# A change to a kernel

A Trainium2 kernel in raw Bass. Each change is traced through the code before it is run; then its result is given, and at the end why.

## The inputs

The reference program's inputs, by name, type and shape:

~~~text
L0_attn_x: float32 [2, 2048, 512]
L0_attn_CQ_w: float32 [128, 512]
L0_attn_CQ_b: float32 [128]
L0_attn_CQC_w: float32 [0, 128]
L0_attn_CQC_b: float32 [0]
L0_attn_CQR_w: float32 [128, 512]
L0_attn_CQR_b: float32 [128]
L0_attn_CKV_w: float32 [128, 512]
L0_attn_CKV_b: float32 [128]
L0_attn_CKR_w: float32 [128, 512]
L0_attn_CKR_b: float32 [128]
L0_attn_CKC_w: float32 [0, 128]
L0_attn_CKC_b: float32 [0]
L0_attn_CV_w: float32 [128, 128]
L0_attn_CV_b: float32 [128]
L0_attn_OUT_w: float32 [512, 128]
L0_attn_OUT_b: float32 [512]
L0_ffn_gate_w: float32 [8, 512]
L0_ffn_w1: float32 [8, 512, 352]
L0_ffn_w2: float32 [8, 352, 512]
L0_ffn_w3: float32 [8, 512, 352]
L0_ffn_sw1: float32 [512, 352]
L0_ffn_sw2: float32 [352, 512]
L0_ffn_sw3: float32 [512, 352]
~~~

## The kernel

This version passes the check below. Parts that the changes do not touch are left out, as marked.

~~~python
import numpy as np
import concourse.bass as bass
from concourse import mybir
from contextlib import ExitStack
B, S, D = 2, 2048, 512
T = B * S
C = 128
NH, HD = 8, 16
E, H = 8, 352
TOP_K, ROUTED_SCALE = 2, 2.5
P = 128
DC = D // P
NT = T // P
TB = S // P
CH = 512
NCH = T // CH
CT = CH // P
QC = S // CH
HC = -(-H // P)
HP = HC * P
HL = H - (HC - 1) * P
G = 4
NG = NH // G
VW = 32
NB = TOP_K * T // P + E - 1
TERMS = [(0, 0), (0, 1), (1, 0), (1, 1), (0, 2), (2, 0)]
KR = len(TERMS) * HD
KM = KR + 3
EPS = 1e-5
NEG = -1e30
fp32, bf16, fp16, i32 = mybir.dt.float32, mybir.dt.bfloat16, mybir.dt.float16, mybir.dt.int32
ALU = mybir.AluOpType
ACT = mybir.ActivationFunctionType
AX = mybir.AxisListType
CONST = {}
# ... lines 36 to 40 left out
CONST_W = _at
CB = {n: (i * P, (i + 1) * P) for i, n in enumerate(("ident", "mask", "mask_t", "before", "ones"))}
def constants():
# ... lines 44 to 48 left out
    put("rev8", np.tile(E - np.arange(E), NT)[None])
    put("iota_be", np.repeat(np.arange(NB), E)[None])
    put("token", np.tile(np.arange(NT) * P, TOP_K)[None] + np.arange(P)[:, None] - T)
# ... lines 52 to 67 left out
    rope = np.stack([np.cos(f), sin], 1).astype(np.float32)
    return c, cb, rope
def run_steps(eng, count, body, u=2):
    for k in range(u):
        body(k, k)
    with eng.Fori(1, count // u - 1) as m:
        for q in range(u):
            body(m * u + q, 2 * u + q)
    for k in range(u * (count // u - 1), count):
        body(k, k)
# ... lines 78 to 104 left out
    def emit(w, item, side):
        plan.append(item)
        done[side] += w
        while due and due[0][0] <= done["a"] + done["b"]:
            plan.append(due.pop(0)[1])
    def later(distance, item):
        due.append((done["a"] + done["b"] + distance, item))
        due.sort(key=lambda x: x[0])
    at = 0
# ... lines 114 to 126 left out
def program(nc, io):
    ctx = ExitStack()
    with ctx:
        sb = lambda name, shape, dt=fp32: ctx.enter_context(nc.sbuf_tensor(name, shape, dt))
        sem = lambda name: ctx.enter_context(nc.semaphore(name))
        dram = lambda name, shape, dt=fp32: nc.dram_tensor(name, shape, dt, kind="Internal").ap()
# ... lines 133 to 138 left out
        cf = lambda n: const[:, CONST[n][0]:CONST[n][1]]
# ... lines 140 to 151 left out
        cursor = [0]
        def carve(words, dt=fp32):
            a = arena[:, cursor[0]:cursor[0] + words]
            cursor[0] += words
            assert cursor[0] <= sh_at
            return a if dt is fp32 else a.bitcast(dt)
        rope = carve(2 * S).rearrange("p (a n) -> p a n", a=2)
        x_in = [carve(CT * D).rearrange("p (t n) -> p t n", t=CT) for _ in range(2)]
        xn_t = [carve(DC * CH).rearrange("p (c n) -> p c n", c=DC) for _ in range(2)]
        gel = [carve(CH) for _ in range(3)]
        rot = [carve(CH) for _ in range(2)]
        rest = carve(CH)
        parts = [carve(2 * 3 * CH // 2, bf16).rearrange("p (a b n) -> p a b n", a=2, b=3) for _ in range(2)]
        v_out = [carve(CT * NH * VW).rearrange("p (t h w) -> p t h w", t=CT, h=NH) for _ in range(2)]
        w_in = carve(3 * D).rearrange("p (a n) -> p a n", a=3)
        w_t = carve(3 * D).rearrange("p (a c n) -> p a c n", a=3, c=DC)
        cv_w, cv_t = carve(C), carve(C)
        out_w = carve(DC * C).rearrange("p (c n) -> p c n", c=DC)
        gate_w = carve(D)
        constb_in = carve(5 * P)
        stack = lambda: carve(G * S // 2, bf16).rearrange("p (j n) -> p j n", j=G)
        beside = cursor[0]
        stack_q, stack_k = [stack()], [stack()]
        cursor[0] = 0
        for _ in range(1, NG):
            stack_q.append(stack())
            stack_k.append(stack())
        v_sb = [carve(TB * G * VW).rearrange("p (t j w) -> p t j w", t=TB, j=G) for _ in range(NG)]
        PS = 2 * G
        probs = carve(PS * CH).rearrange("p (s n) -> p s n", s=PS)
        o_sb = [carve(CH) for _ in range(2)]
        n_sb = [carve(CH) for _ in range(2)]
        inv_den = carve(CH)
        m_raw = carve(2 * 2 * G * CT).rearrange("p (a u i j) -> p a u i j", a=2, u=2, j=G)
        m_neg, m_rest = (carve(G * CT).rearrange("p (i j) -> p i j", j=G) for _ in range(2))
        m_parts = [carve(3 * G * CT // 2, bf16) for _ in range(2)]
        m_rows = [carve(CH // 2, bf16) for _ in range(2)]
        assert cursor[0] <= beside
        b_proj = sb("b_proj", [P, 3])
        b_v = sb("b_v", [P, C])
        stats = sb("stats", [P, CT, 6])
        mv = sb("mv", [P, CT, 2])
        rstd, var, newton = (sb(n, [P, CT]) for n in ("rstd", "var", "newton"))
        N_NORM = 14
# ... lines 196 to 204 left out
        weight = sb("weight", [P, TOP_K * NT])
        slot_i = sb("slot_i", [P, TOP_K * NT], i32)
        idx_i = sb("idx_i", [P, NB], i32)
        cur_i = sb("cur_i", [P, 2], i32)
        cur_s = sb("cur_s", [P, 2], i32)
        eid_i = sb("eid_i", [1, NB], i32)
        sel_b = sb("sel_b", [P, NT * E], bf16)
        oh_row = sb("oh_row", [P, 2, P])
        oh_blk = sb("oh_blk", [P, 2, 2, NB])
        token_rel = sb("token_rel", [P, TOP_K * NT])
        w_slot = sb("w_slot", [P, NB])
        per_e = sb("per_e", [P, 5 * E])
        per_ei = sb("per_ei", [P, E], i32)
        per_s = sb("per_s", [P, 6 * NT])
        slot_f = sb("slot_f", [P, 3, TOP_K * NT])
        slot_t = sb("slot_t", [P, TOP_K * NT], i32)
        eid_f = sb("eid_f", [1, NB])
        psum = ctx.enter_context(nc.psum_tensor("psum", [P, 8, 512], fp32))
        m_bank = psum[0:3 * G, 7, 0:CH // 2].bitcast(bf16)
        s_c = sem("constants_loaded")
        s_cb = sem("bfloat16_constants_ready")
        s_pw = sem("projection_weights_loaded")
        N_PW = 12
        s_wt, s_wte = sem("weights_transposed"), sem("weights_t_ready")
        s_x = [sem(f"x_loaded_{i}") for i in range(2)]
        s_ln = sem("ln_chain")
        s_xn = sem("xn_ready")
        s_xt, s_xte = sem("xn_transposed"), sem("xn_t_ready")
        s_pc, s_pq, s_pk = sem("kv_projected"), sem("q_projected"), sem("k_projected")
        s_gc = sem("kv_gelu_ready")
        s_vp = sem("v_projected")
        s_half = sem("rope_halves_ready")
        s_rope = sem("rope_ready")
        s_gel = sem("qk_gelu_ready")
        s_split = sem("split_chain")
        s_parts = sem("parts_ready")
        s_vout = sem("v_ready")
        s_vpad = sem("v_pad_set")
        s_pst = [sem(f"parts_stored_{i}") for i in range(2)]
        s_kone = sem("k_ones_set")
        s_stack = [sem(f"stacks_loaded_{g}") for g in range(NG)]
        N_STACK = 2 * len(TERMS)
# ... lines 247 to 259 left out
        def pipe(tag):
            names = ("xg_ready", "xt", "xte", "up", "silu", "a", "at", "ate", "dn", "ye", "rows_0", "rows_1",
                     "stored_0", "stored_1")
            return {x: sem(f"{tag}_{x}") for x in names}
# ... lines 264 to 272 left out
        s_oh, s_ohp = sem("one_hot_ready"), sem("one_hot_used")
# ... lines 274 to 276 left out
        NS = len(chunks)
        n_a, n_b, n_pv = (sum(x[0] == w for x in plan) for w in ("A", "B", "PV"))
        misc = [x[:2] for x in plan if x[0] in ("TR", "OT")]
        N_MISC = len(misc)
# ... lines 281 to 283 left out
        used = lambda n, k: 8 * (n - k % 2)
        w1_rows, w3_rows, w2_rows = (io[w].rearrange("e r n -> (e r) n") for w in ("w1", "w3", "w2"))
        used4 = lambda n, k: 4 * (n - k % 4)
        def wait_apart(eng, s, value):
            value = value if isinstance(value, int) else eng.to_reg(value)
            eng.wait_ge(s_c, 32)
            eng.wait_ge(s, value)
        block = ctx.enter_context(nc.Block())
        @block.sync
        def _(sp):
            sp.dma_start(const[:, :], io["const"]).then_inc(s_c, 16)
            sp.dma_start(constb_in, io["constb"]).then_inc(s_c, 16)
            for a, n in enumerate(("wq", "wk", "wc")):
                sp.dma_start(w_in[:, a, :], io[n]).then_inc(s_pw, 16)
            sp.dma_start(cv_w, io["wv"]).then_inc(s_pw, 16)
            sp.dma_start(out_w, io["wo"].rearrange("(c p) n -> p c n", p=P)).then_inc(s_pw, 16)
            sp.dma_start(gate_w[0:E, :], io["gate"]).then_inc(s_pw, 16)
            for a, n in enumerate(("bq", "bk", "bc")):
                sp.dma_start(b_proj[:, a:a + 1], io[n].rearrange("(p a) -> p a", a=1)).then_inc(s_pw, 16)
            sp.dma_start(b_v[:, :], io["bv"].rearrange("(a n) -> a n", a=1).broadcast_to([P, C])).then_inc(s_pw, 16)
            sp.dma_start(out_b[:, :], io["bo"].rearrange("(a n) -> a n", a=1).broadcast_to([P, D])).then_inc(s_pw, 16)
            sp.dma_start(rope, io["rope"]).then_inc(s_pw, 16)
            def load_x(n, k):
                if k >= 2:
                    sp.wait_ge(s_xt, n - 1)
                sp.dma_start(x_in[k % 2], x_chunk[bass.ds(n, 1)].rearrange("a p t d -> p (a t) d")).then_inc(s_x[k % 2], 16)
            def load_stacks(b, g):
                for which, stack in enumerate((stack_q[g], stack_k[g])):
                    for r, term in enumerate(TERMS):
                        src = qk_parts[which, term[which], g * G * HD:(g + 1) * G * HD, b * S:(b + 1) * S]
                        sp.dma_start(stack[r * HD:(r + 1) * HD, :, :],
                                     src.rearrange("(j d) n -> d j n", j=G)).then_inc(s_stack[g], 16)
            def load_values(b):
                for g in range(NG):
                    sp.dma_start(v_sb[g].rearrange("p t j w -> p t (j w)"),
                                 v_tiles[:, b * TB:(b + 1) * TB, g * G * VW:(g + 1) * G * VW]).then_inc(s_vld, 16)
            def projections(n, k):
                if k < NCH - 2:
                    load_x(n + 2, k + 2)
                if k == NCH - 2:
                    for i in range(2):
                        sp.wait_ge(s_pst[i], 16 * 3 * (NCH - 2) // 2)
                    load_stacks(0, 0)
                sp.wait_ge(s_vout, n + 1)
                sp.dma_start(v_tiles[:, bass.ds(n * CT, CT)],
                             v_out[k % 2].rearrange("p t h w -> p t (h w)")).then_inc(s_pst[k % 2], 16)
                sp.wait_ge(s_parts, 2 * n + 2)
                for a in range(2):
                    sp.dma_start(qk_parts[a][:, :, bass.ds(n * CH, CH)].rearrange("b p n -> p b n"),
                                 parts[k % 2][:, a]).then_inc(s_pst[k % 2], 16)
            load_x(0, 0)
            load_x(1, 1)
            sp.dma_start(sh13[:, :, 0:H], io["sw1"].rearrange("(c p) n -> p c n", p=P)).then_inc(s_sw, 16)
            sp.dma_start(sh13[:, :, H + E:], io["sw3"].rearrange("(c p) n -> p c n", p=P)).then_inc(s_sw, 16)
            sp.dma_start(sh2[:, 0:HC - 1, :], io["sw2"][0:(HC - 1) * P].rearrange("(c p) n -> p c n", p=P)).then_inc(s_sw, 16)
            sp.dma_start(sh2[0:HL, HC - 1, :], io["sw2"][(HC - 1) * P:]).then_inc(s_sw, 16)
            run_steps(sp, NCH, projections)
            for i in range(2):
                sp.wait_ge(s_pst[i], 16 * 3 * NCH // 2)
            for k in range(3):
                sp.dma_start(x1[:, k, :], rows(io["x"], k)).then_inc(s_xr[k], 16)
            for b in range(B):
                load_stacks(b, 1)
                load_values(b)
                for item in plan:
                    if item[0] == "TR":
                        _, n, g, c = item
                        sp.wait_ge(s_me, b * N_MISC + misc.index(("TR", n)) + 1)
                        sp.dma_start(stack_q[g][KR:KM, :, c * CH:(c + 1) * CH],
                                     m_rows[n % 2][0:3 * G, :]).then_inc(s_mld[n % 2], 16)
                    if item[0] == "OT":
                        _, n, g, c = item
# ... lines 356 to 365 left out
            def load_attn(n, k):
                if k >= 2:
                    sp.wait_ge(s_op, n - 1)
                sp.dma_start(attn_cur[:, k % 2, :], attn_cols[:, bass.ds(n * P, P)]).then_inc(s_ac[k % 2], 16)
            def load_row(n, k):
                if k >= 4:
                    sp.wait_ge(sh["ye"], n - 3)
                sp.dma_start(x1[:, k % 4, :], rows(io["x"], n)).then_inc(s_xr[k % 4], 16)
            def store_xn2(n, k):
                sp.wait_ge(sh["xg_ready"], n + 1)
                sp.dma_start(rows(xn2_rows, n), xg[:, k % 2, :]).then_inc(s_xns[k % 2], 16)
            def store_y(ss, dst, n, k):
                sp.wait_ge(ss["ye"], n + 1)
                sp.dma_start(rows(dst, n), y_sb[:, k % 2, :]).then_inc(ss[f"stored_{k % 2}"], 16)
            def load_expert(n):
                u13 = arena[:, bass.ds(n * (W13 * E // NT), W13)].rearrange("p (c n) -> p c n", c=DC)
                u2 = arena[:, bass.ds(n * (W2 * E // NT) + E * W13, W2)].rearrange("p (c n) -> p c n", c=HC)
                d, h = D * E // NT, H * E // NT
                sp.dma_start(u13[:, :, 0:H], w1_rows[bass.ds(n * d, D), :].rearrange("(c p) n -> p c n", p=P)).then_inc(s_w, 16)
                sp.dma_start(u13[:, :, H:], w3_rows[bass.ds(n * d, D), :].rearrange("(c p) n -> p c n", p=P)).then_inc(s_w, 16)
                sp.dma_start(u2[:, 0:HC - 1, :],
                             w2_rows[bass.ds(n * h, (HC - 1) * P), :].rearrange("(c p) n -> p c n", p=P)).then_inc(s_w, 16)
                sp.dma_start(u2[0:HL, HC - 1, :], w2_rows[bass.ds(n * h + (HC - 1) * P, HL), :]).then_inc(s_w, 16)
            def shared(n, k):
                if k < NT - 3:
                    load_attn(n + 3, k + 3)
                if k < NT - 2:
                    store_xn2(n + 2, k + 2)
                if k >= 1:
                    store_y(sh, io["out"], n - 1, k - 1)
                if k < NT - 3:
                    load_row(n + 3, k + 3)
                if k % 4 == 0:
                    load_expert(n)
# ... lines 400 to 402 left out
            store_xn2(0, 0)
            store_xn2(1, 1)
            run_steps(sp, NT, shared, 4)
            store_y(sh, io["out"], NT - 1, NT - 1)
        @block.gpsimd
        def _(pool):
            nc.gpsimd.memset(act_sb[:, :, H:], 0.0).then_inc(s_zero, 1)
            for i in range(2):
                nc.gpsimd.memset(v_out[i][:, :, :, HD + 1:], 0.0).then_inc(s_vpad, 1)
                nc.gpsimd.memset(v_out[i][:, :, :, HD:HD + 1], 1.0).then_inc(s_vpad, 1)
            nc.gpsimd.memset(y_sb[:, 0, :], 0.0).then_inc(s_zero_y, 1)
            pool.wait_ge(s_zero_y, 1)
            for rows_of in (xn2_rows, io["out"]):
                pool.dma_start(rows_of[T:T + P, :], y_sb[:, 0, :]).then_inc(s_spare, 16)
            for i in range(2):
                pool.wait_ge(s_pst[i], 16 * 3 * NCH // 2)
            for g in range(NG):
                nc.gpsimd.memset(stack_k[g][KR:KM], 1.0).then_inc(s_kone, 1)
            pool.wait_ge(s_idx, 1)
            pool.wait_ge(s_spare, 32)
            for i in range(2):
                pool.wait_ge(s_xns[i], 16 * NT // 2)
            def gather(n, k):
                if k >= 2:
                    pool.wait_ge(ro["xt"], n - 1)
                nc.gpsimd.tensor_copy(cur_i[:, k % 2:k % 2 + 1], idx_i[:, bass.ds(n, 1)]).then_inc(s_cur, 1)
                wait_apart(pool, s_cur, n + 1)
                nc.gpsimd.indirect_dma_start(
                    out=xg[:, k % 2, :], out_offset=None, in_=xn2_rows[:, :],
                    in_offset=bass.IndirectOffsetOnAxis(ap=cur_i[:, k % 2:k % 2 + 1], axis=0),
                ).then_inc(ro[f"rows_{k % 2}"], 16)
            def scatter(n, k):
                pool.wait_ge(ro["ye"], n + 1)
                if k >= 1:
                    pool.wait_ge(ro[f"stored_{(k - 1) % 2}"], used(n - 1, k - 1) + 16)
                nc.gpsimd.tensor_copy(cur_s[:, k % 2:k % 2 + 1], idx_i[:, bass.ds(n, 1)]).then_inc(s_curs, 1)
                wait_apart(pool, s_curs, n + 1)
                nc.gpsimd.indirect_dma_start(
                    out=io["out"][:, :], out_offset=bass.IndirectOffsetOnAxis(ap=cur_s[:, k % 2:k % 2 + 1], axis=0),
                    in_=y_sb[:, k % 2, :], in_offset=None, compute_op=ALU.add,
                ).then_inc(ro[f"stored_{k % 2}"], 16)
            def routed(n, k):
                if k < NB - 2:
                    gather(n + 2, k + 2)
                if k >= 2:
                    scatter(n - 2, k - 2)
            gather(0, 0)
            gather(1, 1)
            for i in range(2):
                pool.wait_ge(sh[f"stored_{i}"], 16 * NT // 2)
            run_steps(pool, NB, routed)
            scatter(NB - 2, NB - 2)
            scatter(NB - 1, NB - 1)
            for i in range(2):
                pool.wait_ge(ro[f"stored_{i}"], 16 * ((NB + 1 - i) // 2))
        @block.scalar
        def _(act):
            act.wait_ge(s_pw, 16 * N_PW)
            for a in range(3):
                act.wait_ge(s_wt, a + 1)
                nc.scalar.copy(w_t[:, a, :, :], psum[:, a, :].rearrange("p (c n) -> p c n", c=DC)).then_inc(s_wte, 1)
            act.wait_ge(s_wt, 4)
            nc.scalar.copy(out_wt[:, :], psum[:, 3, :]).then_inc(s_wte, 1)
            act.wait_ge(s_wt, 6)
            nc.scalar.copy(cv_t, psum[:, 4, 0:C]).then_inc(s_wte, 1)
            nc.scalar.copy(sh13[:, :, H:H + E], psum[:, 4, C:C + DC * E].rearrange("p (c n) -> p c n", c=DC)).then_inc(s_wte, 1)
            def xt_copy(n, k):
                act.wait_ge(s_xt, n + 1)
                if k >= 2:
                    act.wait_ge(s_pk, n - 1)
                for c in range(DC):
                    i = nc.scalar.copy(xn_t[k % 2][:, c, :], psum[:, c, :])
                i.then_inc(s_xte, 1)
            def projections(n, k):
                act.wait_ge(s_pc, n + 1)
                if k >= 1:
                    act.wait_ge(s_vp, n)
                nc.scalar.activation(gel[2], psum[:, 6, :], ACT.Gelu, bias=b_proj[:, 2:3]).then_inc(s_gc, 1)
                if k < NCH - 1:
                    xt_copy(n + 1, k + 1)
                for a in range(2):
                    act.wait_ge(s_rope, 2 * n + a + 1)
                    if k >= 1:
                        act.wait_ge(s_parts, 2 * n - 1 + a)
                    nc.scalar.activation(gel[a], rot[a], ACT.Gelu).then_inc(s_gel, 1)
            xt_copy(0, 0)
            run_steps(act, NCH, projections)
            with act.Fori(0, B) as b:
                at_b = at_pv = 0
                for item in plan:
                    if item[0] == "B":
                        _, n, g, c, kt, j = item
                        d = max(kt - c * CT, 0)
                        act.wait_ge(s_b, b * n_b + at_b + 1)
                        if at_b >= PS:
                            act.wait_ge(s_pv, b * n_pv + at_b // G - 1)
                        nc.scalar.activation(probs[:, at_b % PS, d * P:], psum[:, 4 + at_b % 2, 0:CH - d * P], ACT.Exp,
                                             scale=float(HD) ** -0.5).then_inc(s_e, 1)
# ... lines 501 to 503 left out
                    if item[0] == "OC":
                        n = item[1]
                        act.wait_ge(s_pv, b * n_pv + at_pv)
                        if n >= 2:
                            act.wait_ge(s_att, b * NS + n - 1)
                        nc.scalar.copy(o_sb[n % 2], psum[:, 6, :]).then_inc(s_oe, 1)
                act.wait_ge(s_pv, (b + 1) * n_pv)
                act.wait_ge(s_att, (b + 1) * NS)
            def experts(ss, count, u):
                def xt_copy(n, k):
                    act.wait_ge(ss["xt"], n + 1)
                    if k >= 2:
                        act.wait_ge(ss["up"], n - 1)
                    nc.scalar.copy(xg_t[:, k % 2], psum[:, 0, :].rearrange("p (c n) -> p c n", c=DC)).then_inc(ss["xte"], 1)
                def at_copy(n, k):
                    act.wait_ge(ss["at"], n + 1)
                    if k >= 2:
                        act.wait_ge(ss["dn"], n - 1)
                    nc.scalar.copy(act_t[:, k % 2], psum[:, 5, 0:HP].rearrange("p (c n) -> p c n", c=HC)).then_inc(ss["ate"], 1)
                def step(n, k):
                    if k < count - 1:
                        xt_copy(n + 1, k + 1)
                    if k >= 1:
                        at_copy(n - 1, k - 1)
                    act.wait_ge(ss["up"], n + 1)
                    if k >= 1:
                        act.wait_ge(ss["a"], n)
                    nc.scalar.activation(silu[:, :], psum[:, 1 + k % 2, 0:H], ACT.Silu).then_inc(ss["silu"], 1)
                xt_copy(0, 0)
                run_steps(act, count, step, u)
                at_copy(count - 1, count - 1)
# ... lines 535 to 539 left out
        def _(pe):
            pe.wait_ge(s_c, 32)
            pe.wait_ge(s_pw, 16 * N_PW)
            for a in range(3):
                for c in range(DC):
# ... lines 545 to 548 left out
            i.then_inc(s_wt, 1)
            nc.tensor.transpose(psum[:, 4, 0:C], cv_w, ident).then_inc(s_wt, 1)
            for c in range(DC):
                i = nc.tensor.transpose(psum[:, 4, C + c * E:C + (c + 1) * E], gate_w[0:E, c * P:(c + 1) * P], ident[0:E, 0:E])
            i.then_inc(s_wt, 1)
            def transposes(n, k):
                pe.wait_ge(s_xn, n + 1)
                if k >= 1:
                    pe.wait_ge(s_xte, n)
                for c in range(DC):
                    for t in range(CT):
                        i = nc.tensor.transpose(psum[:, c, t * P:(t + 1) * P], x_in[k % 2][:, t, c * P:(c + 1) * P], ident)
                i.then_inc(s_xt, 1)
            def projections(n, k):
                pe.wait_ge(s_xte, n + 1)
                for which, bank, done in ((2, 6, s_pc), (0, 4, s_pq), (1, 5, s_pk)):
                    if k >= 1 and which == 2:
                        pe.wait_ge(s_gc, n)
                    elif k >= 1:
                        pe.wait_ge(s_rope, 2 * n - 1 + which)
                    for c in range(DC):
                        i = nc.tensor.matmul(psum[:, bank, :], w_t[:, which, c, :], xn_t[k % 2][:, c, :],
# ... lines 571 to 575 left out
                if k >= 1:
                    pe.wait_ge(s_vout, n)
                for t in range(CT):
                    i = nc.tensor.matmul(psum[:, 7, t * P:(t + 1) * P], gel[2][:, t * P:(t + 1) * P], cv_t, start=True, stop=True)
                i.then_inc(s_vp, 1)
            pe.wait_ge(s_wte, 6)
            transposes(0, 0)
            run_steps(pe, NCH, projections)
            pe.wait_ge(s_kone, NG)
            pe.wait_ge(s_cb, 1)
            pe.wait_ge(s_vout, NCH)
            pe.wait_ge(s_rope, 2 * NCH)
            with pe.Fori(0, B) as b:
                at_a = at_b = at_pv = at_m = 0
                for item in plan:
                    if item[0] == "A":
                        _, n, g, c, i, j, u = item
                        if i == j == u == 0:
# ... lines 594 to 605 left out
                                ins = nc.tensor.matmul(psum[:, bank, w - P:w], identb, cbf("mask"), start=False, stop=True)
                            bank += 1
                        ins.then_inc(s_a, 1)
                        at_a += 1
                    if item[0] == "B":
                        _, n, g, c, kt, j = item
                        if kt == j == 0:
                            pe.wait_ge(s_mld[n % 2], b * (16 * NS // 2) + 16 * (n // 2 + 1))
                        d = max(kt - c * CT, 0)
                        if at_b >= 2:
                            pe.wait_ge(s_e, b * n_b + at_b - 1)
                        bank = 4 + at_b % 2
                        diagonal = kt >= c * CT
# ... lines 619 to 624 left out
                    if item[0] == "PV":
# ... lines 626 to 630 left out
                        if at_pv == 0:
                            pe.wait_ge(s_vld, (b + 1) * (16 * NG))
                        pe.wait_ge(s_e, b * n_b + (at_pv + 1) * G)
                        for j in range(G):
                            ins = nc.tensor.matmul(psum[VW * j:VW * (j + 1), 6, d * P:], v_sb[g][:, kt, j, :],
                                                   probs[:, (at_pv * G + j) % PS, d * P:], start=kt == 0, stop=kt == last)
                        ins.then_inc(s_pv, 1)
                        at_pv += 1
                    if item[0] in ("TR", "OT"):
                        n = item[1]
                        if at_m >= 1:
                            pe.wait_ge(s_me, b * N_MISC + at_m)
                        at_m += 1
                    if item[0] == "TR":
                        pe.wait_ge(s_np, b * NS + n + 1)
                        for i in range(CT):
                            ins = nc.tensor.transpose(m_bank[:, i * P:(i + 1) * P], m_parts[n % 2][:, i * 3 * G:(i + 1) * 3 * G], identb)
                        ins.then_inc(s_m, 1)
                    if item[0] == "OT":
                        pe.wait_ge(s_oe, b * NS + n + 1)
                        nc.tensor.matmul(psum[:, 7, :], cf("den"), o_sb[n % 2], start=True, stop=True).then_inc(s_m, 1)
                pe.wait_ge(s_ar, (b + 1) * n_a)
                pe.wait_ge(s_e, (b + 1) * n_b)
                pe.wait_ge(s_oe, (b + 1) * NS)
                pe.wait_ge(s_me, (b + 1) * N_MISC)
            def experts(ss, count, shared, u):
                def front(n, k):
                    pe.wait_ge(s_ac[k % 2], used(n, k) + 16)
                    if k >= 1:
                        pe.wait_ge(s_x1, n)
                    nc.tensor.matmul(psum[:, 7, :], attn_cur[:, k % 2, :], out_wt[:, :], start=True, stop=True).then_inc(s_op, 1)
                def xt(n, k):
                    if shared:
                        pe.wait_ge(ss["xg_ready"], n + 1)
                    else:
                        pe.wait_ge(ss[f"rows_{k % 2}"], used(n, k) + 16)
                    if k >= 1:
                        pe.wait_ge(ss["xte"], n)
                    for c in range(DC):
                        i = nc.tensor.transpose(psum[:, 0, c * P:(c + 1) * P], xg[:, k % 2, c * P:(c + 1) * P], ident)
                    i.then_inc(ss["xt"], 1)
                def at(n, k):
                    pe.wait_ge(ss["a"], n + 1)
                    if k >= 1:
                        pe.wait_ge(ss["ate"], n)
                    for c in range(HC):
                        i = nc.tensor.transpose(psum[:, 5, c * P:(c + 1) * P], act_sb[:, k % 2, c * P:(c + 1) * P], ident)
                    i.then_inc(ss["at"], 1)
# ... lines 679 to 693 left out
                def down(n, k, e):
                    pe.wait_ge(ss["ate"], n + 1)
                    if k >= 1:
                        pe.wait_ge(ss["ye"], n)
                    for c in range(HC):
                        r = P if c < HC - 1 else HL
                        rhs = sh2[0:r, c, :] if shared else w2[0:r, bass.ds(e, 1), c, :].rearrange("p a n -> p (a n)")
                        i = nc.tensor.matmul(psum[:, 6, :], act_t[0:r, k % 2, c, :], rhs, start=c == 0, stop=c == HC - 1)
                    i.then_inc(ss["dn"], 1)
                def expert(n):
                    return None if shared else pe.value_load(eid_i[0:1, bass.ds(n, 1)], min_val=0, max_val=E - 1)
                def step(n, k):
                    if shared and k < count - 2:
                        front(n + 2, k + 2)
                    if k < count - 1:
                        xt(n + 1, k + 1)
                    if k >= 1:
                        at(n - 1, k - 1)
                    up(n, k, expert(n))
                    if k >= 1:
                        down(n - 1, k - 1, expert(n - 1))
# ... lines 715 to 722 left out
            experts(sh, NT, True, 4)
            pe.wait_ge(s_sel, 1)
            nc.tensor.matmul(psum[:, 7, 0:NT * E], cbf("before"), sel_b[:, :], start=True, stop=True)
            nc.tensor.matmul(psum[:, 7, NT * E:], cbf("ones"), sel_b[:, :], start=True, stop=True).then_inc(s_cnt, 1)
            def one_hot(n, k):
                pe.wait_ge(s_oh, n + 1)
                nc.tensor.matmul(psum[:, 0, 0:2 * NB], oh_row[:, k % 2, :], oh_blk[:, k % 2].rearrange("p a n -> p (a n)"),
                                 start=isinstance(n, int) and n == 0, stop=k == TOP_K * NT - 1).then_inc(s_ohp, 1)
            run_steps(pe, TOP_K * NT, one_hot)
            pe.wait_ge(s_idx, 1)
            pe.wait_ge(s_w, 16 * 4 * E)
            experts(ro, NB, False, 2)
        @block.vector
        def _(dve):
            def link(ins, s, value):
                ins.then_inc(s, 1)
                dve.wait_ge(s, value)
            def norm_stats(tiles, s, at):
                for t, x in enumerate(tiles):
# ... lines 742 to 756 left out
            def norm(n, k):
                dve.wait_ge(s_x[k % 2], used(n, k) + 16)
                if k >= 1:
                    dve.wait_ge(s_xn, n)
                norm_stats([x_in[k % 2][:, t, :] for t in range(CT)], s_ln, N_NORM * n)
                for t in range(CT):
                    i = nc.vector.tensor_scalar(x_in[k % 2][:, t, :], x_in[k % 2][:, t, :], mv[:, t, 0:1], rstd[:, t:t + 1],
                                                ALU.subtract, ALU.mult)
                i.then_inc(s_xn, 1)
            def projections(n, k):
# ... lines 767 to 769 left out
                half = C // 2
                for a, (bank, done) in enumerate(((4, s_pq), (5, s_pk))):
                    dve.wait_ge(done, n + 1)
                    if a == 1:
                        dve.wait_ge(s_rope, 2 * n + 1)
                    elif k >= 1:
                        dve.wait_ge(s_parts, 2 * n)
                    if k >= 1:
                        dve.wait_ge(s_gel, 2 * n - 1 + a)
                    nc.vector.scalar_tensor_tensor(rot[a], psum[:, bank, :], b_proj[:, a:a + 1], rope[:, 0, at], ALU.add, ALU.mult)
                    nc.vector.scalar_tensor_tensor(rest[0:half, :], psum[half:C, bank, :], b_proj[half:C, a:a + 1],
                                                   rope[half:C, 1, at], ALU.add, ALU.mult)
                    link(nc.vector.scalar_tensor_tensor(rest[half:C, :], psum[0:half, bank, :], b_proj[0:half, a:a + 1],
                                                        rope[0:half, 1, at], ALU.add, ALU.mult), s_half, 2 * n + a + 1)
                    nc.vector.tensor_tensor(rot[a], rot[a], rest, ALU.add).then_inc(s_rope, 1)
                dve.wait_ge(s_vp, n + 1)
                if k >= 2:
                    dve.wait_ge(s_pst[k % 2], 3 * used(n, k))
                for t in range(CT):
                    i = nc.vector.tensor_tensor(v_out[k % 2][:, t, :, 0:HD],
                                                psum[:, 7, t * P:(t + 1) * P].rearrange("p (h w) -> p h w", h=NH),
                                                b_v[:, :].rearrange("p (h w) -> p h w", h=NH), ALU.add)
                i.then_inc(s_vout, 1)
                for a in range(2):
                    dve.wait_ge(s_gel, 2 * n + a + 1)
                    if a == 0:
                        dve.wait_ge(s_rope, 2 * n + 2)
                    else:
                        dve.wait_ge(s_parts, 2 * n + 1)
                    pt = parts[k % 2]
                    link(nc.vector.tensor_copy(pt[:, a, 0, :], gel[a]), s_split, 6 * n + 3 * a + 1)
                    link(nc.vector.tensor_tensor(rest, gel[a], pt[:, a, 0, :], ALU.subtract), s_split, 6 * n + 3 * a + 2)
                    link(nc.vector.tensor_copy(pt[:, a, 1, :], rest), s_split, 6 * n + 3 * a + 3)
                    nc.vector.tensor_tensor(pt[:, a, 2, :], rest, pt[:, a, 1, :], ALU.subtract).then_inc(s_parts, 1)
            dve.wait_ge(s_c, 32)
            nc.vector.tensor_copy(constb[:, :], constb_in).then_inc(s_cb, 1)
            dve.wait_ge(s_pw, 16 * N_PW)
            dve.wait_ge(s_vpad, 4)
            norm(0, 0)
            run_steps(dve, NCH, projections)
            for i in range(2):
                dve.wait_ge(s_pst[i], 16 * 3 * NCH // 2)
            with dve.Fori(0, B) as b:
                at_a = at_m = links = 0
                n_links = 4 * NS
                for item in plan:
                    if item[0] == "A":
                        _, n, g, c, i, j, u = item
# ... lines 818 to 820 left out
                        src = psum[:, bank:bank + 2, :].rearrange("p a n -> p (a n)")[:, 0:w]
                        nc.vector.tensor_reduce(m_raw[:, n % 2, u, i, j:j + 1], src, AX.X, ALU.max).then_inc(s_ar, 1)
                        at_a += 1
                    if item[0] == "NP":
# ... lines 825 to 835 left out
                        link(nc.vector.tensor_copy(mp[:, 1], m_rest), s_npc, at + 4)
                        nc.vector.tensor_tensor(mp[:, 2], m_rest, mp[:, 1], ALU.subtract).then_inc(s_np, 1)
                        links += 4
                    if item[0] in ("TR", "OT"):
                        n = item[1]
                        dve.wait_ge(s_m, b * N_MISC + at_m + 1)
                        at_m += 1
                    if item[0] == "TR":
                        if n >= 2:
                            dve.wait_ge(s_mld[n % 2], b * (16 * NS // 2) + 16 * (n // 2))
                        nc.vector.tensor_copy(m_rows[n % 2][0:3 * G, :], m_bank).then_inc(s_me, 1)
                    if item[0] == "OT":
                        if n >= 1:
                            dve.wait_ge(s_att, b * NS + n)
                        link(nc.vector.reciprocal(inv_den, psum[:, 7, :]), s_me, b * N_MISC + at_m)
                        if n >= 2:
                            dve.wait_ge(s_ast[n % 2], b * (16 * G * NS // 2) + 16 * G * (n // 2))
                        nc.vector.tensor_tensor(n_sb[n % 2], o_sb[n % 2], inv_den, ALU.mult).then_inc(s_att, 1)
                dve.wait_ge(s_att, (b + 1) * NS)
                for i in range(2):
# ... lines 856 to 859 left out
            def experts(ss, count, shared, u):
                def front(n, k):
                    row = x1[:, k % 4, :]
                    dve.wait_ge(s_op, n + 1)
                    dve.wait_ge(s_xr[k % 4], used4(n, k) + 16)
                    link(nc.vector.tensor_tensor(row, row, psum[:, 7, :], ALU.add), s_x1, n + 1)
                    link(nc.vector.tensor_tensor(row, row, out_b[:, :], ALU.add), s_fl, (N_NORM + 1) * n + 1)
                    norm_stats([row], s_fl, (N_NORM + 1) * n + 1)
                    if k >= 2:
                        dve.wait_ge(ss["xt"], n - 1)
                        dve.wait_ge(s_xns[k % 2], used(n, k))
                    nc.vector.tensor_scalar(xg[:, k % 2, :], row, mv[:, 0, 0:1], rstd[:, 0:1],
                                            ALU.subtract, ALU.mult).then_inc(ss["xg_ready"], 1)
                def gated(n, k):
                    dve.wait_ge(ss["silu"], n + 1)
                    if k >= 2:
                        dve.wait_ge(ss["at"], n - 1)
                    nc.vector.tensor_tensor(act_sb[:, k % 2, 0:H], psum[:, 3 + k % 2, 0:H], silu[:, :], ALU.mult).then_inc(ss["a"], 1)
                    if shared:
                        nc.vector.tensor_copy(logits[:, bass.ds(n, 1), :].rearrange("p a e -> p (a e)"),
                                              psum[:, 1 + k % 2, H:H + E]).then_inc(s_lg, 1)
                def y(n, k):
                    dve.wait_ge(ss["dn"], n + 1)
                    if k >= 2:
                        dve.wait_ge(ss[f"stored_{k % 2}"], used(n, k))
                    if shared:
                        i = nc.vector.tensor_tensor(y_sb[:, k % 2, :], x1[:, k % 4, :], psum[:, 6, :], ALU.add)
                    else:
                        i = nc.vector.tensor_scalar(y_sb[:, k % 2, :], psum[:, 6, :], w_slot[:, bass.ds(n, 1)], None, ALU.mult)
                    i.then_inc(ss["ye"], 1)
                def step(n, k):
                    if shared and k < count - 2:
                        front(n + 2, k + 2)
                    gated(n, k)
                    if k >= 1:
                        y(n - 1, k - 1)
                if shared:
                    front(0, 0)
                    front(1, 1)
                run_steps(dve, count, step, u)
                y(count - 1, count - 1)
# ... lines 901 to 904 left out
            def step(ins):
                r_at[0] += 1
                link(ins, s_r, r_at[0])
# ... lines 908 to 958 left out
                                         cf("iota_be")[0:1, :].rearrange("p (b e) -> p b e", e=E), ALU.is_le))
            step(nc.vector.tensor_reduce(eid_f[:, :], be, AX.X, ALU.add))
            step(nc.vector.tensor_scalar(eid_i[:, :], eid_f[:, :], float(E - 1), None, ALU.min))
            def one_hot(n, k):
                if k >= 2:
                    dve.wait_ge(s_ohp, n - 1)
                col = bass.ds(n, 1)
                nc.vector.tensor_scalar(oh_row[:, k % 2, :], cf("iota_p"), slot_f[:, 1, col], None, ALU.is_equal)
                nc.vector.tensor_scalar(oh_blk[:, k % 2, 0, :], cf("iota_b"), slot_f[:, 2, col], token_rel[:, col],
                                        ALU.is_equal, ALU.mult)
                nc.vector.tensor_scalar(oh_blk[:, k % 2, 1, :], cf("iota_b"), slot_f[:, 2, col], weight[:, col],
                                        ALU.is_equal, ALU.mult).then_inc(s_oh, 1)
            run_steps(dve, TOP_K * NT, one_hot)
            dve.wait_ge(s_ohp, TOP_K * NT)
            nc.vector.tensor_copy(w_slot[:, :], psum[:, 0, NB:2 * NB])
            nc.vector.tensor_scalar(idx_i[:, :], psum[:, 0, 0:NB], cf("spare_row"), None, ALU.add).then_inc(s_idx, 1)
            experts(ro, NB, False, 2)
_INS = {"L0_attn_x": "x", "L0_attn_CQR_w": "wq", "L0_attn_CQR_b": "bq", "L0_attn_CKR_w": "wk", "L0_attn_CKR_b": "bk",
        "L0_attn_CKV_w": "wc", "L0_attn_CKV_b": "bc", "L0_attn_CV_w": "wv", "L0_attn_CV_b": "bv", "L0_attn_OUT_w": "wo",
        "L0_attn_OUT_b": "bo", "L0_ffn_gate_w": "gate", "L0_ffn_w1": "w1", "L0_ffn_w2": "w2", "L0_ffn_w3": "w3",
        "L0_ffn_sw1": "sw1", "L0_ffn_sw2": "sw2", "L0_ffn_sw3": "sw3"}
def kernel(**inputs):
    import concourse.bacc as bacc
    from concourse.bass_utils import run_bass_kernel_spmd
    nc = bacc.Bacc("TRN2", target_bir_lowering=False, num_devices=1)
    arrays = {short: np.ascontiguousarray(inputs[name]) for name, short in _INS.items()}
    arrays["x"] = arrays["x"].reshape(T, D)
    arrays["const"], arrays["constb"], arrays["rope"] = constants()
    io = {n: nc.dram_tensor(f"in_{n}", a.shape, mybir.dt.from_np(a.dtype), kind="ExternalInput").ap() for n, a in arrays.items()}
    io["out"] = nc.dram_tensor("out_rows", [T + P, D], fp32, kind="ExternalOutput").ap()
    program(nc, io)
    r = run_bass_kernel_spmd(nc, [{f"in_{n}": a for n, a in arrays.items()}], core_ids=[0])
    return r.results[0]["out_rows"][0:T].reshape(B, S, D)
~~~

## The check

Each version is built for the chip and then run in the instruction-level simulator with its race detector on. The run must end, and the outputs must be finite and agree with the reference within bounds. A version can fail by a data race, a semaphore race, a deadlock, NaN or inf, wrong values, a read of memory that it has not written, or a refusal by the build. The simulator fills memory that was never written with NaN and refuses most reads of bytes that still belong to an earlier tile.

## Change 1, to the kernel above

~~~diff
--- before.py
+++ after.py
@@ -160,7 +160,7 @@
         xn_t = [carve(DC * CH).rearrange("p (c n) -> p c n", c=DC) for _ in range(2)]
         gel = [carve(CH) for _ in range(3)]
         rot = [carve(CH) for _ in range(2)]
-        rest = carve(CH)
+        rest, rest_k = carve(CH), carve(CH)
         parts = [carve(2 * 3 * CH // 2, bf16).rearrange("p (a b n) -> p a b n", a=2, b=3) for _ in range(2)]
         v_out = [carve(CT * NH * VW).rearrange("p (t h w) -> p t h w", t=CT, h=NH) for _ in range(2)]
         w_in = carve(3 * D).rearrange("p (a n) -> p a n", a=3)
@@ -168,10 +168,14 @@
         cv_w, cv_t = carve(C), carve(C)
         out_w = carve(DC * C).rearrange("p (c n) -> p c n", c=DC)
         gate_w = carve(D)
-        constb_in = carve(5 * P)
+        constb_in = xn_t[1].rearrange("p c n -> p (c n)")[:, 0:5 * P]
         stack = lambda: carve(G * S // 2, bf16).rearrange("p (j n) -> p j n", j=G)
         beside = cursor[0]
         stack_q, stack_k = [stack()], [stack()]
+        m_raw = carve(2 * 2 * G * CT).rearrange("p (a u i j) -> p a u i j", a=2, u=2, j=G)
+        m_neg, m_rest = (carve(G * CT).rearrange("p (i j) -> p i j", j=G) for _ in range(2))
+        m_parts = [carve(3 * G * CT // 2, bf16) for _ in range(2)]
+        m_rows = [carve(CH // 2, bf16) for _ in range(2)]
         cursor[0] = 0
         for _ in range(1, NG):
             stack_q.append(stack())
@@ -182,10 +186,6 @@
         o_sb = [carve(CH) for _ in range(2)]
         n_sb = [carve(CH) for _ in range(2)]
         inv_den = carve(CH)
-        m_raw = carve(2 * 2 * G * CT).rearrange("p (a u i j) -> p a u i j", a=2, u=2, j=G)
-        m_neg, m_rest = (carve(G * CT).rearrange("p (i j) -> p i j", j=G) for _ in range(2))
-        m_parts = [carve(3 * G * CT // 2, bf16) for _ in range(2)]
-        m_rows = [carve(CH // 2, bf16) for _ in range(2)]
         assert cursor[0] <= beside
         b_proj = sb("b_proj", [P, 3])
         b_v = sb("b_v", [P, C])
@@ -209,8 +209,9 @@
         cur_s = sb("cur_s", [P, 2], i32)
         eid_i = sb("eid_i", [1, NB], i32)
         sel_b = sb("sel_b", [P, NT * E], bf16)
-        oh_row = sb("oh_row", [P, 2, P])
-        oh_blk = sb("oh_blk", [P, 2, 2, NB])
+        GR = 4
+        oh_row = sb("oh_row", [P, 2, GR, P])
+        oh_blk = sb("oh_blk", [P, 2, GR, 2, NB])
         token_rel = sb("token_rel", [P, TOP_K * NT])
         w_slot = sb("w_slot", [P, NB])
         per_e = sb("per_e", [P, 5 * E])
@@ -224,7 +225,8 @@
         s_c = sem("constants_loaded")
         s_cb = sem("bfloat16_constants_ready")
         s_pw = sem("projection_weights_loaded")
-        N_PW = 12
+        N_PW = 11
+        s_rld = sem("rope_loaded")
         s_wt, s_wte = sem("weights_transposed"), sem("weights_t_ready")
         s_x = [sem(f"x_loaded_{i}") for i in range(2)]
         s_ln = sem("ln_chain")
@@ -237,7 +239,7 @@
         s_rope = sem("rope_ready")
         s_gel = sem("qk_gelu_ready")
         s_split = sem("split_chain")
-        s_parts = sem("parts_ready")
+        s_parts, s_parts_k, s_split_k = sem("q_parts_ready"), sem("k_parts_ready"), sem("k_split_chain")
         s_vout = sem("v_ready")
         s_vpad = sem("v_pad_set")
         s_pst = [sem(f"parts_stored_{i}") for i in range(2)]
@@ -302,7 +304,6 @@
                 sp.dma_start(b_proj[:, a:a + 1], io[n].rearrange("(p a) -> p a", a=1)).then_inc(s_pw, 16)
             sp.dma_start(b_v[:, :], io["bv"].rearrange("(a n) -> a n", a=1).broadcast_to([P, C])).then_inc(s_pw, 16)
             sp.dma_start(out_b[:, :], io["bo"].rearrange("(a n) -> a n", a=1).broadcast_to([P, D])).then_inc(s_pw, 16)
-            sp.dma_start(rope, io["rope"]).then_inc(s_pw, 16)
             def load_x(n, k):
                 if k >= 2:
                     sp.wait_ge(s_xt, n - 1)
@@ -327,11 +328,13 @@
                 sp.wait_ge(s_vout, n + 1)
                 sp.dma_start(v_tiles[:, bass.ds(n * CT, CT)],
                              v_out[k % 2].rearrange("p t h w -> p t (h w)")).then_inc(s_pst[k % 2], 16)
-                sp.wait_ge(s_parts, 2 * n + 2)
+                sp.wait_ge(s_parts, n + 1)
+                sp.wait_ge(s_parts_k, n + 1)
                 for a in range(2):
                     sp.dma_start(qk_parts[a][:, :, bass.ds(n * CH, CH)].rearrange("b p n -> p b n"),
                                  parts[k % 2][:, a]).then_inc(s_pst[k % 2], 16)
             load_x(0, 0)
+            sp.dma_start(rope, io["rope"]).then_inc(s_rld, 16)
             load_x(1, 1)
             sp.dma_start(sh13[:, :, 0:H], io["sw1"].rearrange("(c p) n -> p c n", p=P)).then_inc(s_sw, 16)
             sp.dma_start(sh13[:, :, H + E:], io["sw3"].rearrange("(c p) n -> p c n", p=P)).then_inc(s_sw, 16)
@@ -406,6 +409,20 @@
             store_y(sh, io["out"], NT - 1, NT - 1)
         @block.gpsimd
         def _(pool):
+            def split_k(n, k):
+                if k >= 2:
+                    wait_apart(pool, s_pst[k % 2], 3 * used(n, k))
+                if k >= 1:
+                    wait_apart(pool, s_parts_k, n)
+                wait_apart(pool, s_gel, 2 * n + 2)
+                pt = parts[k % 2]
+                nc.gpsimd.tensor_copy(pt[:, 1, 0, :], gel[1]).then_inc(s_split_k, 1)
+                pool.wait_ge(s_split_k, 3 * n + 1)
+                nc.gpsimd.tensor_tensor(rest_k, gel[1], pt[:, 1, 0, :], ALU.subtract).then_inc(s_split_k, 1)
+                wait_apart(pool, s_split_k, 3 * n + 2)
+                nc.gpsimd.tensor_copy(pt[:, 1, 1, :], rest_k).then_inc(s_split_k, 1)
+                pool.wait_ge(s_split_k, 3 * n + 3)
+                nc.gpsimd.tensor_tensor(pt[:, 1, 2, :], rest_k, pt[:, 1, 1, :], ALU.subtract).then_inc(s_parts_k, 1)
             nc.gpsimd.memset(act_sb[:, :, H:], 0.0).then_inc(s_zero, 1)
             for i in range(2):
                 nc.gpsimd.memset(v_out[i][:, :, :, HD + 1:], 0.0).then_inc(s_vpad, 1)
@@ -414,9 +431,12 @@
             pool.wait_ge(s_zero_y, 1)
             for rows_of in (xn2_rows, io["out"]):
                 pool.dma_start(rows_of[T:T + P, :], y_sb[:, 0, :]).then_inc(s_spare, 16)
+            nc.gpsimd.memset(stack_k[0][KR:KM], 1.0).then_inc(s_kone, 1)
+            pool.wait_ge(s_kone, 1)
+            run_steps(pool, NCH, split_k)
             for i in range(2):
                 pool.wait_ge(s_pst[i], 16 * 3 * NCH // 2)
-            for g in range(NG):
+            for g in range(1, NG):
                 nc.gpsimd.memset(stack_k[g][KR:KM], 1.0).then_inc(s_kone, 1)
             pool.wait_ge(s_idx, 1)
             pool.wait_ge(s_spare, 32)
@@ -483,7 +503,7 @@
                 for a in range(2):
                     act.wait_ge(s_rope, 2 * n + a + 1)
                     if k >= 1:
-                        act.wait_ge(s_parts, 2 * n - 1 + a)
+                        act.wait_ge((s_parts, s_parts_k)[a], n)
                     nc.scalar.activation(gel[a], rot[a], ACT.Gelu).then_inc(s_gel, 1)
             xt_copy(0, 0)
             run_steps(act, NCH, projections)
@@ -581,10 +601,8 @@
             pe.wait_ge(s_wte, 6)
             transposes(0, 0)
             run_steps(pe, NCH, projections)
-            pe.wait_ge(s_kone, NG)
             pe.wait_ge(s_cb, 1)
-            pe.wait_ge(s_vout, NCH)
-            pe.wait_ge(s_rope, 2 * NCH)
+            pe.wait_ge(s_xte, NCH)
             with pe.Fori(0, B) as b:
                 at_a = at_b = at_pv = at_m = 0
                 for item in plan:
@@ -609,6 +627,8 @@
                         at_a += 1
                     if item[0] == "B":
                         _, n, g, c, kt, j = item
+                        if at_b == 0:
+                            pe.wait_ge(s_kone, NG)
                         if kt == j == 0:
                             pe.wait_ge(s_mld[n % 2], b * (16 * NS // 2) + 16 * (n // 2 + 1))
                         d = max(kt - c * CT, 0)
@@ -638,6 +658,9 @@
                         at_pv += 1
                     if item[0] in ("TR", "OT"):
                         n = item[1]
+                        if at_m == 0:
+                            pe.wait_ge(s_vout, NCH)
+                            pe.wait_ge(s_rope, 2 * NCH)
                         if at_m >= 1:
                             pe.wait_ge(s_me, b * N_MISC + at_m)
                         at_m += 1
@@ -726,9 +749,11 @@
             nc.tensor.matmul(psum[:, 7, NT * E:], cbf("ones"), sel_b[:, :], start=True, stop=True).then_inc(s_cnt, 1)
             def one_hot(n, k):
                 pe.wait_ge(s_oh, n + 1)
-                nc.tensor.matmul(psum[:, 0, 0:2 * NB], oh_row[:, k % 2, :], oh_blk[:, k % 2].rearrange("p a n -> p (a n)"),
-                                 start=isinstance(n, int) and n == 0, stop=k == TOP_K * NT - 1).then_inc(s_ohp, 1)
-            run_steps(pe, TOP_K * NT, one_hot)
+                for r in range(GR):
+                    i = nc.tensor.matmul(psum[:, 0, 0:2 * NB], oh_row[:, k % 2, r, :], oh_blk[:, k % 2, r].rearrange("p a n -> p (a n)"),
+                                         start=k == 0 and r == 0, stop=k == TOP_K * NT // GR - 1 and r == GR - 1)
+                i.then_inc(s_ohp, 1)
+            run_steps(pe, TOP_K * NT // GR, one_hot)
             pe.wait_ge(s_idx, 1)
             pe.wait_ge(s_w, 16 * 4 * E)
             experts(ro, NB, False, 2)
@@ -773,7 +798,7 @@
                     if a == 1:
                         dve.wait_ge(s_rope, 2 * n + 1)
                     elif k >= 1:
-                        dve.wait_ge(s_parts, 2 * n)
+                        dve.wait_ge(s_parts, n)
                     if k >= 1:
                         dve.wait_ge(s_gel, 2 * n - 1 + a)
                     nc.vector.scalar_tensor_tensor(rot[a], psum[:, bank, :], b_proj[:, a:a + 1], rope[:, 0, at], ALU.add, ALU.mult)
@@ -790,25 +815,20 @@
                                                 psum[:, 7, t * P:(t + 1) * P].rearrange("p (h w) -> p h w", h=NH),
                                                 b_v[:, :].rearrange("p (h w) -> p h w", h=NH), ALU.add)
                 i.then_inc(s_vout, 1)
-                for a in range(2):
-                    dve.wait_ge(s_gel, 2 * n + a + 1)
-                    if a == 0:
-                        dve.wait_ge(s_rope, 2 * n + 2)
-                    else:
-                        dve.wait_ge(s_parts, 2 * n + 1)
-                    pt = parts[k % 2]
-                    link(nc.vector.tensor_copy(pt[:, a, 0, :], gel[a]), s_split, 6 * n + 3 * a + 1)
-                    link(nc.vector.tensor_tensor(rest, gel[a], pt[:, a, 0, :], ALU.subtract), s_split, 6 * n + 3 * a + 2)
-                    link(nc.vector.tensor_copy(pt[:, a, 1, :], rest), s_split, 6 * n + 3 * a + 3)
-                    nc.vector.tensor_tensor(pt[:, a, 2, :], rest, pt[:, a, 1, :], ALU.subtract).then_inc(s_parts, 1)
+                dve.wait_ge(s_gel, 2 * n + 1)
+                dve.wait_ge(s_rope, 2 * n + 2)
+                pt = parts[k % 2]
+                link(nc.vector.tensor_copy(pt[:, 0, 0, :], gel[0]), s_split, 3 * n + 1)
+                link(nc.vector.tensor_tensor(rest, gel[0], pt[:, 0, 0, :], ALU.subtract), s_split, 3 * n + 2)
+                link(nc.vector.tensor_copy(pt[:, 0, 1, :], rest), s_split, 3 * n + 3)
+                nc.vector.tensor_tensor(pt[:, 0, 2, :], rest, pt[:, 0, 1, :], ALU.subtract).then_inc(s_parts, 1)
             dve.wait_ge(s_c, 32)
             nc.vector.tensor_copy(constb[:, :], constb_in).then_inc(s_cb, 1)
             dve.wait_ge(s_pw, 16 * N_PW)
             dve.wait_ge(s_vpad, 4)
             norm(0, 0)
+            dve.wait_ge(s_rld, 16)
             run_steps(dve, NCH, projections)
-            for i in range(2):
-                dve.wait_ge(s_pst[i], 16 * 3 * NCH // 2)
             with dve.Fori(0, B) as b:
                 at_a = at_m = links = 0
                 n_links = 4 * NS
@@ -962,14 +982,15 @@
             def one_hot(n, k):
                 if k >= 2:
                     dve.wait_ge(s_ohp, n - 1)
-                col = bass.ds(n, 1)
-                nc.vector.tensor_scalar(oh_row[:, k % 2, :], cf("iota_p"), slot_f[:, 1, col], None, ALU.is_equal)
-                nc.vector.tensor_scalar(oh_blk[:, k % 2, 0, :], cf("iota_b"), slot_f[:, 2, col], token_rel[:, col],
-                                        ALU.is_equal, ALU.mult)
-                nc.vector.tensor_scalar(oh_blk[:, k % 2, 1, :], cf("iota_b"), slot_f[:, 2, col], weight[:, col],
-                                        ALU.is_equal, ALU.mult).then_inc(s_oh, 1)
-            run_steps(dve, TOP_K * NT, one_hot)
-            dve.wait_ge(s_ohp, TOP_K * NT)
+                for r in range(GR):
+                    col = bass.ds(n * GR + r, 1)
+                    nc.vector.tensor_scalar(oh_row[:, k % 2, r, :], cf("iota_p"), slot_f[:, 1, col], None, ALU.is_equal)
+                    for a, value in enumerate((token_rel, weight)):
+                        i = nc.vector.tensor_scalar(oh_blk[:, k % 2, r, a, :], cf("iota_b"), slot_f[:, 2, col], value[:, col],
+                                                    ALU.is_equal, ALU.mult)
+                i.then_inc(s_oh, 1)
+            run_steps(dve, TOP_K * NT // GR, one_hot)
+            dve.wait_ge(s_ohp, TOP_K * NT // GR)
             nc.vector.tensor_copy(w_slot[:, :], psum[:, 0, NB:2 * NB])
             nc.vector.tensor_scalar(idx_i[:, :], psum[:, 0, 0:NB], cf("spare_row"), None, ALU.add).then_inc(s_idx, 1)
             experts(ro, NB, False, 2)
~~~

### Trace

1. Hunks in order.
 - `rest_k` is carved after `rest`.
 - `constb_in` becomes a view of `xn_t[1]`.
 - `m_raw`, `m_neg`, `m_rest`, `m_parts` and `m_rows` move behind the first stacks.
 - `oh_row` and `oh_blk` gain a `GR` dimension.
 - `N_PW` becomes 11, and `s_rld` covers the moved rope load.
 - `s_parts` is split into `s_parts` and `s_parts_k`, and `s_split_k` is new. SP waits on both parts semaphores.
 - Pool gains `split_k`, and its `s_kone` memsets are divided.
 - ACT waits on a per-operand parts semaphore.
 - PE's waits before attention change. `s_kone` moves to the first B, and `s_vout`/`s_rope` to the first TR/OT.
 - The one-hot loops on PE and DVE go in groups of four.
 - DVE loses the k split and its `s_pst` wait before attention.

2. Arena, phase one, in words: rope 0–4096, x_in to 8192, xn_t to 12288, gel to 13824, rot to 14848, rest to 15360, rest_k to 15872, parts to 18944, v_out to 20992, w_in to 22528, w_t to 24064, cv_w/cv_t to 24320, out_w to 24832, gate_w to 25344. So `beside` = 25344. Two stacks of 4096 reach 33536. The m tiles add 64 + 32 + 48 + 512 = 656, to 34192. `sh_at` is left out. The expert loads cover 8 × (2816 + 1536) = 34816 words by the printed offsets if W13 and W2 are those shapes, so 34192 would stay below that. The rewound half is 8192 + 4096 + 4096 + 1024 + 1024 + 512 = 18944, below 25344, so the assert holds.

3. SBUF outside the arena grows by 3072 B (`oh_row`) and 3408 B (`oh_blk`). Does it still fit? Lines 133–151 and 196–204 are left out, so the total cannot be formed. This stays a residual risk, not a finding.

4. `constb_in` over `xn_t[1]`: who overwrites those 640 words? ACT's `xt_copy(1, 1)` does, after `s_xt` ≥ 2. PE's `transposes(1, 1)` waits `s_xn` ≥ 2, incremented by DVE in norm 1. DVE reads `constb_in` in its first copy, well ahead of that, and norm's own waits stand between. The Trainium skill's page on PSUM states that VectorE's queue is strict FIFO, so the copy cannot still be pending behind that chain. The load itself is covered by `dve.wait_ge(s_c, 32)`.

5. Load counts: w_in 3, cv_w 1, out_w 1, gate 1, b_proj 3, b_v 1, out_b 1 give 11, matching `N_PW`. Rope is read in the printed lines only by DVE, after `dve.wait_ge(s_rld, 16)`.

6. `split_k`, n = 0: no storage wait; `s_gel` ≥ 2 is the second Gelu. The copy makes `s_split_k` 1, the subtract 2, the copy 3, each awaited, and the last subtract makes `s_parts_k` 1. At n = 2, `3 * used` = 3·8·2 = 48 on `s_pst[0]`: one v store and two parts stores. At n = 3, 3·8·(3−1) = 48 on `s_pst[1]`. At n = 7, 3·8·6 = 144, three earlier odd chunks. Split waits at n = 7 are 22, 23, 24, matching three increments per trip.

7. Could 48 be met by chunk 2's v store while a chunk-0 parts store is unfinished? That store needs `s_vout` ≥ 3, and DVE writes chunk 2's `v_out` only after `dve.wait_ge(s_pst[k % 2], 3 * used(n, k))`, also 48. The substitution is impossible.

8. Reuse of gel[1] and rest_k: ACT overwrites gel[1] for chunk n after `s_parts_k` ≥ n. That increment belongs to the final subtract, issued after `s_split_k` = 3n, so both gel[1] readers of chunk n−1 are done. Pool's own `wait_apart(pool, s_parts_k, n)` protects rest_k. DVE's `rest` is reused after `s_parts` ≥ n, now one per chunk; in the split, `s_rope` ≥ 2n+2 still protects it.

9. Pool operands: gel, parts and rest_k are SBUF, so its lack of PSUM access does not bite. Start partitions agree. Each dependent pair has a semaphore wait, which the Trainium skill's GPSIMD page asks for where cores differ. Mixed fp32/bf16 inputs on this engine are not refused by anything the skill says; the build's acceptance is a small residue. The alternation of `pool.wait_ge` and `wait_apart` changes no threshold, since `s_c` is already 32.

10. Can the loops cycle? Pool chunk n needs ACT's Gelu n; ACT needs Pool's chunk n−1; SP stores n after both parts; Pool n+2 needs that store. Each arrow points to an earlier chunk or an earlier stage. The pads and first `s_kone` memset precede `split_k`, so DVE's `s_vpad` ≥ 4 is reached.

11. PE at attention: `s_xte` ≥ 8 frees banks 0–3. A's bank lines (594–605) are left out, and so is the row range it uses. B takes banks 4–5, PV 6, TR/OT 7. Does B overrun phase-one reads of banks 4–5? `s_kone` ≥ 2 comes only after Pool's both waits for `s_pst` = 192, and those stores need all parts, hence all ropes. PV follows B's exponentials, so bank 6 is covered. TR waits `s_vout` 8 and `s_rope` 16, so bank 7 is free.

12. Starting A early: PE may block for `s_stack[1]` until SP finishes stores. All phase-one matmuls are already issued ahead of it, so DVE, ACT, Pool and SP can drain. No cycle arises from printed lines.

13. DVE's removed `s_pst` wait: what does it now write early? `m_raw` and its companions lie at 33536–34192, outside every phase-one tile. `n_sb` and `inv_den` (17408–18944) cover parts[1], but they follow `s_m` for an OT, which follows `s_oe`, PV and `s_vld`. SP loads the values only after `s_pst` reached 192. ACT's probs (12288–16384) cover gel, rot, rest, rest_k and the head of parts[0]; `s_b` follows B, which follows `s_kone`.

14. First stack: `stack_k[0][KR:KM]` is rows 96–98 and the DMA fills rows 0–95 of the same tile, so they are disjoint. That tile no longer overlaps phase-one storage, so the early memset is free. `stack_k[1]` overlaps x_in and is still set after the `s_pst` waits.

15. Expert 7's load would cover the relocated m tiles. By then SP has passed `store_xn2(0, 0)`, which needs DVE's post-attention norm, and PE's attention exits on `s_me`; m_rows DMAs were awaited through `s_mld` before B.

16. One-hot: 64/4 = 16 trips, u = 2: 0–1, then m 1..6 giving 2–13, then 14–15. Start occurs only at k = 0, r = 0; stop at k = 15, r = 3; loop k is 2 or 3. Columns are 4n + r, from 0 to 63. Four DVE groups fill one half, and the last increment in that FIFO releases PE. Trip 2 waits `s_ohp` ≥ 1, freeing half 0. The rhs is 2·71 = 142 columns, within a bank, and the final wait is 16.

17. Weighing: no certain fault appears. The riskiest new access is ACT's probs write over parts and rest_k, closed by the `s_kone` gate behind both `s_pst` waits. Residues are the unseen SBUF total, A's unseen banks and Pool's mixed operands. The forecast is that the version passes.

Verdict before the run: it passes the check (chance of passing: 77 in 100).

### Result

The version passed the check.

## Why change 1 passed

A near version failed with a data race:

~~~text
RaceCondition: Serialization hazard (Pool instruction with Q7 core 0 writing SBUF partitions 96-111 then Pool instruction with Q7 core 6 writing SBUF partitions 96-111): the earlier instruction is Pool instruction #13 and engine Pool is only synchronized with Pool instructions through #10 when the current instruction issues; two Q7 cores both reading, or both writing, the same 16 SBUF partitions at the same time can corrupt data and hang the Pool engine (seen on trn2 hardware). Make the Pool engine wait for the earlier instruction's completion before it issues the current one.
Earlier instruction:
[cut]
~~~

From that version to this one:

~~~diff
--- before.py
+++ after.py
@@ -433,4 +433,5 @@
                 pool.dma_start(rows_of[T:T + P, :], y_sb[:, 0, :]).then_inc(s_spare, 16)
             nc.gpsimd.memset(stack_k[0][KR:KM], 1.0).then_inc(s_kone, 1)
+            pool.wait_ge(s_kone, 1)
             run_steps(pool, NCH, split_k)
             for i in range(2):
~~~

The weak place is Pool's move of `nc.gpsimd.memset(stack_k[0][KR:KM], 1.0)` in front of `split_k`. `KR` is 96 and `KM` 99. A Pool instruction's cores count from its operand's start partition, so this memset uses core 0 on partitions 96–98. The first split copy into `pt[:, 1, 0, :]` starts at partition 0, so its core 6 writes 96–111.

The bytes differ, but the message states the deciding rule: two Q7 cores must not both write the same 16 partitions at once, and Pool must wait first. The skill's GPSIMD page adds only that Pool issue order is no barrier between cores.

`pool.wait_ge(s_kone, 1)` supplies that wait; the second memset comes later, so only this one can meet it. The near version lacks just that line. The message names core 0, then core 6, on 96–111; the pair is likely this memset and the first split copy, as the listing is cut. `split_k`'s waits on `s_c` and `s_gel` do not cover the memset.

The later `stack_k[1]` memset follows both `s_pst` waits of 192, which need every `s_parts_k`. In the kernel before, the memsets shared start 96, and Pool's next compute followed `s_idx`, downstream of PE's `pe.wait_ge(s_kone, NG)`.

On a chip. No chip run of this version is shown, and a pass in the simulator leaves that open.

The trace in hindsight. The forecast was right, but the trace never examined the line that keeps the change safe. Step 14 judged the early memset by bytes alone ("disjoint"); step 9 weighed only `split_k`'s own operands; step 17 ranked the probs write riskiest.

False in step 14: "no longer overlaps phase-one storage"; `stack_k[0]` lay past `beside` before the change too. False in step 16: "loop k is 2 or 3"; `body(m * u + q, 2 * u + q)` with u = 2 gives 4 or 5, so start and stop still fall outside the loop.

Steps 2, 3, 11 and 12 leaned on left-out lines. The pass settles, for build and simulator, the SBUF total and Pool's mixed operands.

To carry over. When a Pool instruction starting at a nonzero partition is moved next to one starting at partition 0, map each one's Q7 cores from its own start partition, and look for a completion wait between them even where their bytes are disjoint.
